# A change to a kernel

A Trainium2 kernel in raw Bass. Each change is traced through the code before it is run; then its result is given, and at the end why.

## The inputs

The reference program's inputs, by name, type and shape:

~~~text
x: float32 [32, 128, 128]
ctx_1024: float32 [32, 128, 128]
mask_BxS2_bk0: bool [32, 128]
L0_xattn_rms_scale: float32 [128]
L0_xattn_q_w: float32 [4, 128, 32]
L0_xattn_kv_w: float32 [2, 1, 128, 32]
L0_xattn_out_w: float32 [4, 32, 128]
L0_ffn_in_proj_w: float32 [384, 128]
L0_ffn_in_proj_b: float32 [384]
L0_ffn_out_w: float32 [128, 128]
L0_ffn_out_b: float32 [128]
L0_ffn_gate_w: float32 [8, 128]
L0_ffn_gate_b: float32 [8]
L0_ffn_w1: float32 [8, 512, 128]
L0_ffn_b1: float32 [8, 512]
L0_ffn_w2: float32 [8, 128, 512]
L0_ffn_b2: float32 [8, 128]
L0_ffn_ln1_g: float32 [128]
L0_ffn_ln1_b: float32 [128]
L0_ffn_ln2_g: float32 [128]
L0_ffn_ln2_b: float32 [128]
~~~

## The kernel

This version passes the check below. Parts that the changes do not touch are left out, as marked.

~~~python
from contextlib import ExitStack
import numpy as np
import concourse.bass as bass
from concourse import mybir
F32 = mybir.dt.float32
F32R = mybir.dt.float32r
BF16 = mybir.dt.bfloat16
U8 = mybir.dt.uint8
U32 = mybir.dt.uint32
ALU = mybir.AluOpType
ACT = mybir.ActivationFunctionType
AX_X = mybir.AxisListType.X
P = 128
D = 128
S = 32
T = 128
NH, HD = 4, 32
FH, FD = 16, 8
QUAD = 4
E, F, FC = 8, 512, 4
ROUTE = 17
GB = 4
NG = S // GB
CT = 16
NC = T // CT
TOK = 512
NQ = CT // 4
FILL = 2.3819763e38
EPS_LN, EPS_RMS = 1e-5, 1e-6
V_B1, V_B2, V_INB, V_G1, V_BE1, V_RMS, V_GATE, V_ROWS = 0, 32, 40, 43, 44, 45, 46, 54
def run_steps(eng, n, step):
    step(0, 0, True, False)
    with eng.Fori(0, (n - 2) // 2) as i:
        step(i * 2 + 1, 1, False, False)
        step(i * 2 + 2, 0, False, False)
    step(n - 1, (n - 1) % 2, False, True)
def build(nc, a, out):
    with ExitStack() as whole:
        def sb(name, shape, dt=F32, ctx=whole):
            return ctx.enter_context(nc.sbuf_tensor(name, shape, dt))
        def sem(name):
            return whole.enter_context(nc.semaphore(name))
        dram_res = nc.dram_tensor("residuals", [S, T, 2, D], F32, kind="Internal").ap()
# ... lines 44 to 57 left out
        psum = [whole.enter_context(nc.psum_tensor(f"bank{i}", [P, TOK], F32)) for i in range(4)]
        ps_s = whole.enter_context(nc.psum_tensor("bank_s", [P, 4, TOK], F32))
        block_a(nc, a, sem, psum, ps_s, locals())
        block_b(nc, a, out, sem, psum, ps_s, locals())
def block_a(nc, a, sem, psum, ps_s, m):
# ... lines 63 to 68 left out
    with ExitStack() as ctx:
        def sb(name, shape, dt=F32):
            return ctx.enter_context(nc.sbuf_tensor(name, shape, dt))
# ... lines 72 to 142 left out
        def seqs(tile, g):
            return tile[:, bass.ts(g, GB), :]
        def ts_of(tile, g):
            return tile[:, :, bass.ts(g, GB)].rearrange("p t s -> p s t")
        block = ctx.enter_context(nc.Block())
        @block.sync
        def _(sp):
            sp.dma_start(ident[:, :], a["ident"]).then_inc(ld_w[0], 16)
            for row, n, src in ((V_B1, 32, a["b1"].rearrange("e (c f) -> (e c) f", c=FC)), (V_B2, E, a["b2"]),
                                (V_INB, 3, a["in_b"].rearrange("(c f) -> c f", c=3)),
                                (V_G1, 1, a["ln1_g"].rearrange("(a f) -> a f", a=1)),
                                (V_BE1, 1, a["ln1_b"].rearrange("(a f) -> a f", a=1)),
                                (V_RMS, 1, a["rms"].rearrange("(a f) -> a f", a=1)), (V_GATE, E, a["gate_w"])):
                sp.dma_start(vec_rows[row:row + n, :], src).then_inc(ld_w[0], 16)
            for g in range(NG):
                if g >= 2:
                    sp.wait_ge(ld_x[g % 2], g // 2 * 32)
                sp.dma_start(seqs(x_all, g), x_g[g]).then_inc(ld_x[g % 2], 16)
                sp.dma_start(seqs(c_all, g), c_g[g]).then_inc(ld_x[g % 2], 16)
            def step(g, p, first, last):
                sp.wait_ge(src_sb, g * GB + GB)
                sp.dma_start(res_g[g], x1[:, p]).then_inc(stored[p], 16)
            run_steps(sp, NG, step)
            for p in range(2):
                sp.wait_ge(stored[p], 16 * NG // 2)
# ... lines 168 to 205 left out
            def evac_v(g, p):
                act.wait_ge(fv_ps, g + 1)
                if not isinstance(g, int) or g > 1:
                    act.wait_ge(enc_ps, g - 1)
                nc.scalar.activation(v_tok[:, p, :, :], f0[:, 0:GB * HD], ACT.Copy).then_inc(v_sb, 1)
            def evac_src(g):
                act.wait_ge(srct_ps, g + 1)
                nc.scalar.activation(src_t[:, :], r0[:, :], ACT.Copy).then_inc(srct_sb, 1)
                nc.scalar.activation(ts_of(src_all, g), r0[:, :].rearrange("p (s t) -> p s t", s=GB), ACT.Copy
                                     ).then_inc(srct_sb, 1)
            def evac_bq(g):
                act.wait_ge(bq_ps, g + 1)
                act.wait_ge(small_w, 7)
                nc.scalar.activation(ts_of(q_all, g), r0[:, :].rearrange("p (s t) -> p s t", s=GB), ACT.Identity,
                                     bias=q_bias[:, 0:1], scale=FD ** -0.5).then_inc(bq_sb, 1)
# ... lines 221 to 223 left out
            def step(g, p, first, last):
                if not first:
                    evac_src(g - 1)
                if not last:
                    norm_ctx(g + 1)
                    evac_front(g + 1)
                if not first:
                    evac_bq(g - 1)
                for h in range(NH):
                    act.wait_ge(max_sb, g * NH + h + 1)
                    if not first:
                        act.wait_ge(pt_ps, g * NH - NH + h + 1)
                        act.wait_ge(rec_sb, g * NH - NH + h + 1)
                    for b in range(GB):
                        nc.scalar.activation(probs[:, h, b, :], ps_s[:, h, b * T:(b + 1) * T], ACT.Exp,
                                             bias=neg_max[:, h, b:b + 1], accum_out=row_sum[:, h, b:b + 1]
                                             ).then_inc(exp_sb, 1)
                if not last:
                    evac_v(g + 1, 1 - p)
                for h in range(2):
                    act.wait_ge(pt_ps, g * NH + h + 1)
                    if not first:
                        act.wait_ge(enc_ps, g)
                    nc.scalar.activation(probs_t[:, h, :, :], ps_s[:, h, :], ACT.Copy).then_inc(pt_act, 1)
                act.wait_ge(enc_ps, g + 1)
                if not first:
                    act.wait_ge(op_ps, g)
                nc.scalar.activation(enc_t[:, :], r0[:, :], ACT.Copy).then_inc(enc_sb, 1)
# ... lines 252 to 255 left out
        def _(dve):
# ... lines 257 to 260 left out
            dve.wait_ge(ld_w[2], 48)
            nc.vector.tensor_scalar(rms1[:, :], vec[:, V_RMS:V_RMS + 1], 1.0, None, ALU.add).then_inc(small_w, 1)
            dve.wait_ge(small_w, 3)
            nc.vector.tensor_scalar(wq[:, :, :], wq_raw[:, :, :], rms1[:, 0:1], HD ** -0.5, ALU.mult, ALU.mult
# ... lines 265 to 281 left out
            def hold(cell):
                nc.vector.memset(held[:, cell:cell + 1], 0.0)
            def stats_in(g, p):
# ... lines 285 to 300 left out
                nc.vector.tensor_scalar(var_in[:, 0:GB], mv[:, 0:GB, 1], 1.0 + EPS_RMS, EPS_RMS * EPS_LN,
                                        ALU.mult, ALU.add).then_inc(in_var, 1)
                nc.vector.tensor_tensor(msq[:, :], mv[:, GB:, 0], mv[:, GB:, 0], ALU.mult).then_inc(in_var, 1)
                dve.wait_ge(in_var, g * 3 + 2)
# ... lines 305 to 314 left out
                def table(n):
                    return rope[:, n:n + 1, :].to_broadcast([P, GB, T])
                def cols(t):
                    return t[:, :].rearrange("p (s t) -> p s t", s=GB)
# ... lines 319 to 329 left out
            def evac_bk(g):
                dve.wait_ge(bk_ps, g + 1)
                nc.vector.tensor_scalar(ts_of(k_all, g), r0[:, :].rearrange("p (s t) -> p s t", s=GB),
                                        vec[:, V_INB + 1:V_INB + 2], None, ALU.add).then_inc(bk_sb, 1)
            def mask_of(g, p):
                nc.vector.tensor_scalar(mask_g[:, p, :], mask_u8[:, bass.ts(g, TOK)], FILL, -FILL, ALU.mult, ALU.add
                                        ).then_inc(mask_rdy, 1)
# ... lines 337 to 340 left out
            def step(g, p, first, last):
                if not last:
                    mask_of(g + 1, 1 - p)
                    stats_in(g + 1, 1 - p)
                for h in range(NH):
                    dve.wait_ge(sc_ps, g * NH + h + 1)
                    if not first:
                        dve.wait_ge(exp_sb, g * 16 - 16 + 4 * h + 4)
                    nc.vector.tensor_reduce(neg_max[:, h, :], ps_s[:, h, :].rearrange("p (s t) -> p s t", s=GB),
                                            AX_X, ALU.max, negate=True).then_inc(max_sb, 1)
                if not last:
                    norm_x(g + 1)
                    rotate(g + 1)
                if not first:
                    evac_bk(g - 1)
                for h in range(NH):
                    dve.wait_ge(exp_sb, g * 16 + 4 * h + 4)
                    if not first:
                        dve.wait_ge(prob_sb, g * NH - NH + h + 1)
                    nc.vector.reciprocal(row_rec[:, h, :], row_sum[:, h, :]).then_inc(rec_sb, 1)
                    dve.wait_ge(rec_sb, g * NH + h + 1)
                    nc.vector.tensor_tensor(probs[:, h, :, :], probs[:, h, :, :],
                                            row_rec[:, h, :].unsqueeze(2).to_broadcast([P, GB, T]), ALU.mult
                                            ).then_inc(prob_sb, 1)
                for h in range(2, NH):
                    dve.wait_ge(pt_ps, g * NH + h + 1)
                    if not first:
                        dve.wait_ge(enc_ps, g)
                    nc.vector.tensor_copy(probs_t[:, h, :, :], ps_s[:, h, :]).then_inc(pt_dve, 1)
                dve.wait_ge(op_ps, g + 1)
                if not first:
                    dve.wait_ge(stored[1 - p], g * 8 + 8 * p)
                nc.vector.tensor_tensor(x1[:, p, :, 0, :], r0[:, :].rearrange("p (s d) -> p s d", s=GB),
                                        seqs(x_all, g), ALU.add).then_inc(x1_sb, 1)
                dve.wait_ge(x1_sb, g + 1)
                if not first:
                    dve.wait_ge(mv1_s, g * GB)
                for b in range(GB):
                    nc.vector.bn_stats(stats1[:, b, :], x1[:, p, b, 0, :]).then_inc(st1, 1)
                if not first:
                    dve.wait_ge(src_sb, g * GB)
                dve.wait_ge(st1, g * GB + GB)
                hold(1)
                for b in range(GB):
                    nc.vector.bn_aggr(mv1[:, b, :], stats1[:, b, :]).then_inc(mv1_s, 1)
                dve.wait_ge(mv1_s, g * GB + GB)
                nc.vector.tensor_scalar(var1[:, :], mv1[:, :, 1], EPS_LN, None, ALU.add).then_inc(var1_s, 1)
                dve.wait_ge(rstd1_s, g + 1)
                if not first:
                    dve.wait_ge(srct_ps, g)
                for b in range(GB):
                    nc.vector.tensor_scalar(x1[:, p, b, 1, :], x1[:, p, b, 0, :], mv1[:, b, 0:1], rstd1[:, b:b + 1],
                                            ALU.subtract, ALU.mult).then_inc(src_sb, 1)
# ... lines 394 to 396 left out
        def _(pool):
            def rstd_of_inputs(g):
                pool.wait_ge(in_var, g * 3 + 3)
                if not isinstance(g, int) or g > 0:
                    pool.wait_ge(xn_sb, g * GB)
                    pool.wait_ge(mn_sb, g * GB)
                nc.gpsimd.tensor_tensor(rstd_in[:, :], var_in[:, :], neg_half[:, :], ALU.pow).then_inc(in_rstd, 1)
            def rotated(g, p):
                pool.wait_ge(rq, g * 2 + 2)
                if not isinstance(g, int) or g > 1:
                    pool.wait_ge(sc_ps, g * NH - NH)
                nc.gpsimd.tensor_tensor(q_r[:, p, :, :], q_cos[:, :].rearrange("p (s t) -> p s t", s=GB),
                                        q_sin[:, :].rearrange("p (s t) -> p s t", s=GB), ALU.add).then_inc(q_rdy, 1)
                pool.wait_ge(rk, g * 2 + 2)
                nc.gpsimd.tensor_tensor(k_r[:, p, :, :], k_cos[:, :].rearrange("p (s t) -> p s t", s=GB),
                                        k_sin[:, :].rearrange("p (s t) -> p s t", s=GB), ALU.add).then_inc(k_rdy, 1)
            pool.wait_ge(ld_w[0], 16 * 8)
            pool.wait_ge(ld_w[2], 48)
            nc.gpsimd.tensor_copy(ident_bf[:, :], ident[:, :])
            nc.gpsimd.tensor_copy(sel_bf[:, :, :], sel_f[:, :, :])
            pool.wait_ge(small_w, 2)
            rstd_of_inputs(0)
            rotated(0, 0)
            def step(g, p, first, last):
                if not last:
                    rstd_of_inputs(g + 1)
                    rotated(g + 1, 1 - p)
                pool.wait_ge(var1_s, g + 1)
                nc.gpsimd.tensor_tensor(rstd1[:, :], var1[:, :], neg_half[:, 0:GB], ALU.pow).then_inc(rstd1_s, 1)
            run_steps(pool, NG, step)
# ... lines 427 to 480 left out
            def back_transposes(g, p):
                pe.wait_ge(src_sb, g * GB + GB)
                for b in range(GB):
                    mm = nc.tensor.transpose(r0[:, b * P:(b + 1) * P], x1[:, p, b, 1, :], ident[:, :])
                mm.then_inc(srct_ps, 1)
            def back_q(g):
                pe.wait_ge(srct_sb, g * 2 + 2)
                nc.tensor.matmul(r0[:, :], proj_t[:, 0, :], src_t[:, :], start=True, stop=True).then_inc(bq_ps, 1)
            def back_k(g):
                pe.wait_ge(bq_sb, g + 1)
                nc.tensor.matmul(r0[:, :], proj_t[:, 1, :], src_t[:, :], start=True, stop=True).then_inc(bk_ps, 1)
# ... lines 492 to 494 left out
            def step(g, p, first, last):
                pe.wait_ge(mask_rdy, g + 1)
                pe.wait_ge(q_rdy, g + 1)
                pe.wait_ge(k_rdy, g + 1)
                if not first:
                    pe.wait_ge(pt_act, g * 2)
                    pe.wait_ge(pt_dve, g * 2)
                for h in range(NH):
                    rows = slice(h * HD, (h + 1) * HD)
                    for b in range(GB):
                        cols = slice(b * T, (b + 1) * T)
                        nc.tensor.matmul(ps_s[:, h, cols], ones_bf[h * HD:h * HD + 1, :],
                                         mask_g[h * HD:h * HD + 1, p, cols], start=True, stop=False)
                        mm = nc.tensor.matmul(ps_s[:, h, cols], q_r[rows, p, b, :], k_r[rows, p, b, :],
                                              start=False, stop=True)
                    mm.then_inc(sc_ps, 1)
                if not first:
                    back_transposes(g - 1, 1 - p)
                if not last:
                    front_transposes(g + 1)
                if not first:
                    back_q(g - 1)
                if not last:
                    front_q(g + 1)
                if not first:
                    back_k(g - 1)
                if not last:
                    front_kv(g + 1)
                for h in range(NH):
                    pe.wait_ge(prob_sb, g * NH + h + 1)
                    for b in range(GB):
                        mm = nc.tensor.transpose(ps_s[:, h, b * T:(b + 1) * T], probs[:, h, b, :], ident[:, :])
                    mm.then_inc(pt_ps, 1)
                pe.wait_ge(pt_act, g * 2 + 2)
                pe.wait_ge(pt_dve, g * 2 + 2)
                pe.wait_ge(v_sb, g + 1)
                if not first:
                    pe.wait_ge(bk_sb, g)
                for b in range(GB):
                    for h in range(NH):
                        mm = nc.tensor.matmul(r0[h * HD:(h + 1) * HD, b * T:(b + 1) * T], v_tok[:, p, b, :],
                                              probs_t[:, h, b, :], start=True, stop=True)
                mm.then_inc(enc_ps, 1)
                pe.wait_ge(enc_sb, g + 1)
                for b in range(GB):
                    mm = nc.tensor.matmul(r0[:, b * D:(b + 1) * D], enc_t[:, b * T:(b + 1) * T], wo_x[:, :],
                                          start=True, stop=True)
                mm.then_inc(op_ps, 1)
# ... lines 543 to 546 left out
def block_b(nc, a, out, sem, psum, ps_s, m):
# ... lines 548 to 554 left out
    with ExitStack() as ctx:
        def sb(name, shape, dt=F32):
            return ctx.enter_context(nc.sbuf_tensor(name, shape, dt))
# ... lines 558 to 568 left out
        res = sb("res", [P, 2, NQ, 2, D])
# ... lines 570 to 630 left out
        def later(g, k):
            return not isinstance(g, int) or g >= k
        @block.sync
        def _(sp):
            consts = [(quad_mask[:, :], a["quad_mask"]), (row_mask[:, :], a["row_mask"]),
                      (iota8[:, :, :], a["iota8"]),
                      (out_bias[:, :], a["out_b"].unsqueeze(0).to_broadcast([P, D])),
                      (gate_bias[:, :], a["gate_b"].unsqueeze(0).to_broadcast([P, E])),
                      (g2[:, :], a["ln2_g"].unsqueeze(0).to_broadcast([P, D])),
                      (be2[:, :], a["ln2_b"].unsqueeze(0).to_broadcast([P, D]))]
            assert len(consts) == 7
            def load_q(c, p):
                if later(c, 2):
                    sp.wait_ge(sc_ps, c * 4 - 4)
                sp.dma_start(q_c[:, p], q_all[:, bass.ts(c, CT), :]).then_inc(ld_q[p], 16)
            def load_res(c, p):
                for j in range(4):
                    sp.dma_start(res[j * S:(j + 1) * S, p, :, :, :].rearrange("s q two d -> s q (two d)"),
                                 res_c[c, j]).then_inc(ld_r[p], 16)
            def store(c, p):
                sp.wait_ge(of_sb, c + 1)
                for j in range(4):
                    sp.dma_start(out_c[c, j], res[j * S:(j + 1) * S, p, :, 0, :]).then_inc(sent, 16)
            for dst, src in consts:
                sp.dma_start(dst, src).then_inc(ld_c, 16)
            for c in range(2):
                load_q(c, c)
                load_res(c, c)
            with sp.Fori(0, (NC - 2) // 2) as i:
                for p in range(2):
                    load_q(i * 2 + (p + 2), p)
                    store(i * 2 + p, p)
                    sp.wait_ge(sent, (i * 2 + (p + 1)) * 64)
                    load_res(i * 2 + (p + 2), p)
            store(NC - 2, 0)
            store(NC - 1, 1)
            sp.wait_ge(sent, 64 * NC)
        @block.scalar
        def _(act):
            def exps(c, groups=range(4)):
                for g in groups:
                    act.wait_ge(sub_sb, c * 4 + g + 1)
                    nc.scalar.activation(ex[:, g, :], ex[:, g, :], ACT.Exp).then_inc(ex_sb, 1)
            def probs(c):
                for g in range(2):
                    act.wait_ge(pt_ps, c * 4 + g + 1)
                    if later(c, 1):
                        act.wait_ge(av_ps, c)
                    nc.scalar.activation(ex_t[:, g, :], ps_s[:, g, :], ACT.Copy).then_inc(pt_act, 1)
            def context(c):
                act.wait_ge(ct_ps, c + 1)
                if later(c, 1):
                    act.wait_ge(o_ps, c)
                nc.scalar.activation(ctx_t[:, :], ps_s[:, 1, :], ACT.Identity, bias=vec[:, V_INB + 2:V_INB + 3]
                                     ).then_inc(ct_sb, 1)
            def tokens(c, p):
                act.wait_ge(tt_ps, c + 1)
                if later(c, 2):
                    act.wait_ge(h_rdy, c * 32 - 32)
                nc.scalar.activation(tok_hi[:, p, :], ps_s[:, 3, :], ACT.Identity, bias=vec[:, V_BE1:V_BE1 + 1],
                                     scale=vec[:, V_G1:V_G1 + 1]).then_inc(thi_sb, 1)
            def route_exp(c):
                act.wait_ge(gap_sb, c + 1)
                nc.scalar.activation(gap_e[:, :], gap[:, :], ACT.Exp).then_inc(route_e, 1)
            def combine(c, p):
                act.wait_ge(cmb_ps, c + 1)
                if later(c, 2):
                    act.wait_ge(cb_ps, c * 8 - 7)
                nc.scalar.activation(comb_t[:, p, :], a_ps[0:3 * E, :].bitcast(BF16)[:, 0:TOK], ACT.Copy
                                     ).then_inc(cmb_sb, 1)
            def weights(c, e):
                act.wait_ge(cb_ps, c * 8 + e + 1)
                if later(c, 1) or e >= 2:
                    act.wait_ge(term_sb, c * 8 + e - 1)
                nc.scalar.activation(comb_b[:, e % 2, :], a_ps[:, :], ACT.Copy).then_inc(cb_sb, 1)
            def relus(c, e, half):
                for f in (2 * half, 2 * half + 1):
                    act.wait_ge(h_rdy, c * 32 + e * 4 + f + 1)
                    if later(c, 1) or e >= 2:
                        act.wait_ge(y_rdy, c * 8 + e - 1)
                    nc.scalar.activation(hid[:, e % 2, f, :], h_ps[f % 2][:, :], ACT.Relu,
                                         bias=vec[:, V_B1 + e * FC + f:V_B1 + e * FC + f + 1]).then_inc(h_sb, 1)
            exps(0)
            probs(0)
            context(0)
            tokens(0, 0)
            route_exp(0)
            def step(c, p, first, last):
                for e in range(E):
                    relus(c, e, 0)
                    if e:
                        weights(c, e - 1)
                    if e == 2 and not last:
                        exps(c + 1, (0, 1))
                    relus(c, e, 1)
                    if e == 0:
                        combine(c, p)
                    if last:
                        continue
                    if e == 2:
                        exps(c + 1, (2, 3))
                    if e == 3:
                        probs(c + 1)
                    if e == 4:
                        context(c + 1)
                    if e == 6:
                        tokens(c + 1, 1 - p)
                weights(c, E - 1)
                if not last:
                    route_exp(c + 1)
            run_steps(act, NC, step)
        @block.vector
        def _(dve):
            dve.wait_ge(ld_c, 112)
            def hold(cell):
                nc.vector.memset(held[:, cell:cell + 1], 0.0)
            def keys(c):
                if later(c, 1):
                    dve.wait_ge(sc_ps, c * 4)
                for h in range(QUAD):
                    nc.vector.tensor_scalar(k_bd[:, :, h, :], k_all[:, bass.ts(c, CT), :], quad_mask[:, h:h + 1], None,
                                            ALU.mult).then_inc(kbd_rdy, 1)
            def repeat_tokens(c):
                if later(c, 1):
                    dve.wait_ge(v_ps, c * 4)
                nc.vector.tensor_copy(s_c[:, :, :, :], src_all[:, bass.ts(c, CT), :].unsqueeze(2).to_broadcast(
                    [P, CT, 4, S])).then_inc(s_rdy, 1)
            def values(c):
                mask = row_mask[:, :].unsqueeze(1).unsqueeze(3).to_broadcast([P, 16, QUAD, FD])
                for q in range(NQ):
                    dve.wait_ge(v_ps, c * 4 + q + 1)
                    if later(c, 1):
                        dve.wait_ge(av_ps, c)
                    nc.vector.tensor_tensor(
                        v_bd[:, q * 4:q * 4 + 4, :, :, :].rearrange("p t g h d -> p (t g) h d"),
                        ps_s[:, q, :].rearrange("p (n h d) -> p n h d", h=QUAD, d=FD), mask, ALU.mult
                    ).then_inc(v_rdy, 1)
            def softmax_in(c, groups=range(4)):
                for g in groups:
                    dve.wait_ge(sc_ps, c * 4 + g + 1)
                    if later(c, 1):
                        dve.wait_ge(sub_sb, c * 4 - 4 + g + 1)
                        dve.wait_ge(pt_ps, c * 4 - 4 + g + 1)
                    v = ps_s[:, g, :].rearrange("p (r s) -> p r s", s=S)
                    nc.vector.tensor_reduce(neg_max[:, g, :], v, AX_X, ALU.max, negate=True).then_inc(mx_sb, 1)
                    dve.wait_ge(mx_sb, c * 4 + g + 1)
                    nc.vector.tensor_tensor(ex[:, g, :].rearrange("p (r s) -> p r s", s=S), v,
                                            neg_max[:, g, :].unsqueeze(2).to_broadcast([P, 16, S]), ALU.add
                                            ).then_inc(sub_sb, 1)
            def sums(c):
                if later(c, 1):
                    dve.wait_ge(rec_sb, c)
                for g in range(4):
                    dve.wait_ge(ex_sb, c * 4 + g + 1)
                    nc.vector.tensor_reduce(row_sum[:, g, :], ex[:, g, :].rearrange("p (r s) -> p r s", s=S),
                                            AX_X, ALU.add).then_inc(sum_sb, 1)
                dve.wait_ge(sum_sb, c * 4 + 4)
                if later(c, 1):
                    dve.wait_ge(ctx_sb, c * 4)
                nc.vector.reciprocal(row_rec[:, :, :], row_sum[:, :, :]).then_inc(rec_sb, 1)
            def probs(c):
                for g in range(2, 4):
                    dve.wait_ge(pt_ps, c * 4 + g + 1)
                    if later(c, 1):
                        dve.wait_ge(av_ps, c)
                    nc.vector.tensor_copy(ex_t[:, g, :], ps_s[:, g, :]).then_inc(pt_dve, 1)
            def context(c):
                dve.wait_ge(av_ps, c + 1)
                dve.wait_ge(rec_sb, c + 1)
                if later(c, 1):
                    dve.wait_ge(ct_ps, c)
                for g in range(4):
                    cols = slice(g * 32, g * 32 + 32)
                    nc.vector.tensor_tensor(
                        ctx_tok[:, :, cols].rearrange("p q (h d) -> p q h d", h=QUAD),
                        ps_s[:, 0, :].rearrange("p (q n) -> p q n", q=NQ)[:, :, cols].rearrange(
                            "p q (h d) -> p q h d", h=QUAD),
                        row_rec[:, g, :].rearrange("p (q h) -> p q h", q=NQ).unsqueeze(3).to_broadcast(
                            [P, NQ, QUAD, FD]), ALU.mult).then_inc(ctx_sb, 1)
            def norm1(c, p):
                dve.wait_ge(o_ps, c + 1)
                dve.wait_ge(bias_in, c + 1)
                y_in = res[:, p, :, 1, :]
                nc.vector.tensor_tensor(y_in, ps_s[:, 2, :].rearrange("p (q d) -> p q d", q=NQ),
                                        res[:, p, :, 1, :], ALU.add).then_inc(yin_sb, 1)
                dve.wait_ge(yin_sb, c + 1)
                if later(c, 1):
                    dve.wait_ge(mv2_s, c * 4)
                    dve.wait_ge(yh_sb, c * 4)
                for q in range(NQ):
                    nc.vector.bn_stats(stats[:, q, :], y_in[:, q, :]).then_inc(st2, 1)
                dve.wait_ge(st2, c * 4 + 4)
                hold(2)
                for q in range(NQ):
                    nc.vector.bn_aggr(mv[:, q, :], stats[:, q, :]).then_inc(mv2_s, 1)
                dve.wait_ge(mv2_s, c * 4 + 4)
                nc.vector.tensor_scalar(var[:, :], mv[:, :, 1], EPS_LN, None, ALU.add).then_inc(var2_s, 1)
                dve.wait_ge(rstd2_s, c + 1)
                if later(c, 1):
                    dve.wait_ge(tt_ps, c)
                for q in range(NQ):
                    nc.vector.tensor_scalar(y_hat[:, q, :], y_in[:, q, :], mv[:, q, 0:1], rstd[:, q:q + 1],
                                            ALU.subtract, ALU.mult).then_inc(yh_sb, 1)
            def tokens(c, p):
                dve.wait_ge(tt_ps, c + 1)
                if later(c, 2):
                    dve.wait_ge(z_sb, c - 1)
                dve.wait_ge(thi_sb, c + 1)
                nc.vector.tensor_scalar(tok_t[:, p, :], ps_s[:, 3, :], vec[:, V_G1:V_G1 + 1], vec[:, V_BE1:V_BE1 + 1],
                                        ALU.mult, ALU.add).then_inc(tok_sb, 1)
                dve.wait_ge(tok_sb, c + 1)
                if later(c, 2):
                    dve.wait_ge(h_rdy, c * 32 - 32)
                nc.vector.tensor_tensor(tok_lo[:, p, :], tok_t[:, p, :], tok_hi[:, p, :].bitcast(F32), ALU.subtract
                                        ).then_inc(tlo_sb, 1)
            def routing(c):
                n = [0]
                def link(ins):
                    n[0] += 1
                    ins.then_inc(route, 1)
                    dve.wait_ge(route, c * ROUTE + n[0])
                dve.wait_ge(g_ps, c + 1)
                link(nc.vector.tensor_tensor(logit[:, :, :], ps_s[:, 0, 0:NQ * E].rearrange("p (q e) -> p q e", q=NQ),
                                             gate_bias[:, :].unsqueeze(1).to_broadcast([P, NQ, E]), ALU.add))
                hold(4)
                for q in range(NQ):
                    ins = nc.vector.max(top[:, q, :], logit[:, q, :])
                link(ins)
                nc.vector.tensor_tensor(gap[:, :], top[:, :, 1], top[:, :, 0], ALU.subtract).then_inc(gap_sb, 1)
                for q in range(NQ):
                    ins = nc.vector.max_index(top_i[:, q, :], top[:, q, :], logit[:, q, :])
                link(ins)
                link(nc.vector.tensor_copy(top_f[:, :, :], top_i[:, :, 0:2]))
                dve.wait_ge(route_e, c + 1)
                link(nc.vector.tensor_scalar(wt_den[:, :], gap_e[:, :], 1.0, None, ALU.add))
                link(nc.vector.reciprocal(wt[:, :, 0], wt_den[:, :]))
                link(nc.vector.tensor_tensor(wt[:, :, 1], wt[:, :, 0], gap_e[:, :], ALU.mult))
                for k in range(2):
                    link(nc.vector.tensor_tensor(pick[:, k, :, :], iota8[:, :, :],
                                                 top_f[:, :, k:k + 1].to_broadcast([P, NQ, E]), ALU.is_equal))
                for k in range(2):
                    link(nc.vector.tensor_tensor(pick[:, k, :, :], pick[:, k, :, :],
                                                 wt[:, :, k:k + 1].to_broadcast([P, NQ, E]), ALU.mult))
                link(nc.vector.tensor_tensor(comb[:, :, :], pick[:, 0, :, :], pick[:, 1, :, :], ALU.add))
                if later(c, 1):
                    dve.wait_ge(cmb_ps, c)
                link(nc.vector.tensor_copy(part_bf[:, :, 0, :], comb[:, :, :]))
                link(nc.vector.tensor_tensor(rest[:, 0, :, :], comb[:, :, :], part_bf[:, :, 0, :], ALU.subtract))
                link(nc.vector.tensor_copy(part_bf[:, :, 1, :], rest[:, 0, :, :]))
                link(nc.vector.tensor_tensor(rest[:, 1, :, :], rest[:, 0, :, :], part_bf[:, :, 1, :], ALU.subtract))
                link(nc.vector.tensor_copy(part_bf[:, :, 2, :], rest[:, 1, :, :]))
                assert n[0] == ROUTE
            def weigh(c, e, p):
                dve.wait_ge(y_rdy, c * E + e + 1)
                dve.wait_ge(cb_sb, c * E + e + 1)
                if e == 0:
                    pass
                elif e >= 3:
                    dve.wait_ge(acc_sb, c * (E - 1) + e - 2)
                elif later(c, 1):
                    dve.wait_ge(acc_sb, c * (E - 1))
                dst = acc[:, p, :] if e == 0 else term[:, e % 2, :]
                nc.vector.scalar_tensor_tensor(dst, y_ps[:, :], vec[:, V_B2 + e:V_B2 + e + 1], comb_b[:, e % 2, :],
                                               ALU.add, ALU.mult).then_inc(term_sb, 1)
            def finish(c, p):
                dve.wait_ge(z_ps, c + 1)
                z = a_ps[:, :].rearrange("p (q d) -> p q d", q=NQ)
                for q in range(NQ):
                    nc.vector.bn_stats(stats3[:, q, :], z[:, q, :]).then_inc(st3, 1)
                dve.wait_ge(st3, c * NQ + NQ)
                hold(3)
                for q in range(NQ):
                    nc.vector.bn_aggr(mv3[:, q, :], stats3[:, q, :]).then_inc(mv3_s, 1)
                dve.wait_ge(mv3_s, c * NQ + NQ)
                nc.vector.tensor_scalar(var3[:, :], mv3[:, :, 1], EPS_LN, None, ALU.add).then_inc(var3_s, 1)
                dve.wait_ge(rstd3_s, c + 1)
                for q in range(NQ):
                    nc.vector.tensor_scalar(o_hat[:, q, :], z[:, q, :], mv3[:, q, 0:1], rstd3[:, q:q + 1],
                                            ALU.subtract, ALU.mult).then_inc(oh_sb, 1)
                dve.wait_ge(oh_sb, c * NQ + NQ)
                nc.vector.tensor_tensor(o_hat[:, :, :], o_hat[:, :, :], g2[:, :].unsqueeze(1).to_broadcast([P, NQ, D]),
                                        ALU.mult).then_inc(om_sb, 1)
                dve.wait_ge(om_sb, c + 1)
                dve.wait_ge(x1b_sb, c + 1)
                nc.vector.tensor_tensor(res[:, p, :, 0, :], o_hat[:, :, :], res[:, p, :, 0, :], ALU.add
                                        ).then_inc(of_sb, 1)
            repeat_tokens(0)
            keys(0)
            values(0)
            softmax_in(0)
            sums(0)
            probs(0)
            context(0)
            norm1(0, 0)
            tokens(0, 0)
            routing(0)
            def step(c, p, first, last):
                if not last:
                    repeat_tokens(c + 1)
                    keys(c + 1)
                    values(c + 1)
                    softmax_in(c + 1, (0, 1))
                weigh(c, 0, p)
                if not last:
                    softmax_in(c + 1, (2, 3))
                weigh(c, 1, p)
                if not first:
                    finish(c - 1, 1 - p)
                if not last:
                    sums(c + 1)
                weigh(c, 2, p)
                if not last:
                    probs(c + 1)
                weigh(c, 3, p)
                if not last:
                    context(c + 1)
                weigh(c, 4, p)
                if not last:
                    norm1(c + 1, 1 - p)
                weigh(c, 5, p)
                if not last:
                    tokens(c + 1, 1 - p)
                weigh(c, 6, p)
                if not last:
                    routing(c + 1)
                weigh(c, 7, p)
            run_steps(dve, NC, step)
            finish(NC - 1, 1)
        @block.gpsimd
        def _(pool):
            pool.wait_ge(ld_c, 112)
            def biases(c, p):
                pool.wait_ge(ld_r[p], c * 32 + (64 - 32 * p))
                nc.gpsimd.tensor_tensor(res[:, p, :, 1, :], res[:, p, :, 1, :],
                                        out_bias[:, :].unsqueeze(1).to_broadcast([P, NQ, D]), ALU.add
                                        ).then_inc(bias_in, 1)
                nc.gpsimd.tensor_tensor(res[:, p, :, 0, :], res[:, p, :, 0, :],
                                        be2[:, :].unsqueeze(1).to_broadcast([P, NQ, D]), ALU.add).then_inc(x1b_sb, 1)
            def rstd_1(c):
                pool.wait_ge(var2_s, c + 1)
                if later(c, 1):
                    pool.wait_ge(yh_sb, c * NQ)
                nc.gpsimd.tensor_tensor(rstd[:, :], var[:, :], neg_half[:, 0:NQ], ALU.pow).then_inc(rstd2_s, 1)
            def rstd_2(c):
                pool.wait_ge(var3_s, c + 1)
                nc.gpsimd.tensor_tensor(rstd3[:, :], var3[:, :], neg_half[:, 0:NQ], ALU.pow).then_inc(rstd3_s, 1)
            def add(c, e, p):
                pool.wait_ge(term_sb, c * E + e + 1)
                if later(c, 1) or e > 1:
                    pool.wait_ge(acc_sb, c * (E - 1) + e - 1)
                nc.gpsimd.tensor_tensor(acc[:, p, :], acc[:, p, :], term[:, e % 2, :], ALU.add).then_inc(acc_sb, 1)
            def residual(c, p):
                pool.wait_ge(acc_sb, (c + 1) * (E - 1))
                nc.gpsimd.tensor_tensor(acc[:, p, :], acc[:, p, :], tok_t[:, p, :], ALU.add).then_inc(z_sb, 1)
            biases(0, 0)
            rstd_1(0)
            def step(c, p, first, last):
                if not first:
                    rstd_2(c - 1)
                add(c, 1, p)
                add(c, 2, p)
                if not last:
                    biases(c + 1, 1 - p)
                add(c, 3, p)
                if not last:
                    rstd_1(c + 1)
                for e in range(4, E):
                    add(c, e, p)
                residual(c, p)
            run_steps(pool, NC, step)
            rstd_2(NC - 1)
        @block.tensor
        def _(pe):
            pe.wait_ge(ld_c, 112)
            def values(c):
                pe.wait_ge(s_rdy, c + 1)
                if later(c, 1):
                    pe.wait_ge(route, c * ROUTE - ROUTE + 1)
                for q in range(NQ):
                    for j in range(4):
                        mm = nc.tensor.matmul(ps_s[:, q, j * P:(j + 1) * P], s_c[:, q * 4 + j, :, :], proj_t[:, 2, :],
                                              start=True, stop=True)
                    mm.then_inc(v_ps, 1)
            def scores_wait(c, p):
                pe.wait_ge(ld_q[p], c * 8 + (16 - 8 * p))
                pe.wait_ge(kbd_rdy, c * QUAD + QUAD)
                pe.wait_ge(v_rdy, c * 4 + 4)
            def scores(c, p, q):
                for g in range(4):
                    rows = slice(g * 32, g * 32 + 32)
                    for j in range(4):
                        t = q * 4 + j
                        mm = nc.tensor.matmul(ps_s[j * S:(j + 1) * S, g, q * P:(q + 1) * P], q_c[rows, p, t, :],
                                              k_bd[rows, t, :, :], start=True, stop=True)
                    if q == NQ - 1:
                        mm.then_inc(sc_ps, 1)
            def probs(c, groups=range(4)):
                for g in groups:
                    pe.wait_ge(ex_sb, c * 4 + g + 1)
                    for q in range(NQ):
                        mm = nc.tensor.transpose(ps_s[:, g, q * P:(q + 1) * P], ex[:, g, q * P:(q + 1) * P], ident[:, :])
                    mm.then_inc(pt_ps, 1)
            def attend(c):
                pe.wait_ge(pt_act, c * 2 + 2)
                pe.wait_ge(pt_dve, c * 2 + 2)
                for q in range(NQ):
                    for g in range(4):
                        for j in range(4):
                            o = q * P + g * 32
                            mm = nc.tensor.matmul(ps_s[j * S:(j + 1) * S, 0, o:o + 32],
                                                  ex_t[:, g, q * P + j * S:q * P + (j + 1) * S],
                                                  v_bd[:, q * 4 + j, g, :, :], start=True, stop=True)
                mm.then_inc(av_ps, 1)
            def turn(bank, tile, done):
                for q in range(NQ):
                    mm = nc.tensor.transpose(bank[:, q * P:(q + 1) * P], tile[:, q, :], ident[:, :])
                mm.then_inc(done, 1)
            def context(c):
                pe.wait_ge(ctx_sb, c * 4 + 4)
                turn(ps_s[:, 1, :], ctx_tok, ct_ps)
            def out_proj(c):
                pe.wait_ge(ct_sb, c + 1)
                for q in range(NQ):
                    mm = nc.tensor.matmul(ps_s[:, 2, q * D:(q + 1) * D], ctx_t[:, q * P:(q + 1) * P], proj_t[:, 3, :],
                                          start=True, stop=True)
                mm.then_inc(o_ps, 1)
            def tokens(c):
                pe.wait_ge(yh_sb, c * NQ + NQ)
                turn(ps_s[:, 3, :], y_hat, tt_ps)
            def gate(c, p):
                pe.wait_ge(tok_sb, c + 1)
                for q in range(NQ):
                    mm = nc.tensor.matmul(ps_s[:, 0, q * E:(q + 1) * E], tok_t[:, p, q * P:(q + 1) * P],
                                          vec[:, V_GATE:V_GATE + E], start=True, stop=True)
                mm.then_inc(g_ps, 1)
            def combine(c):
                pe.wait_ge(route, c * ROUTE + ROUTE)
                if later(c, 1):
                    pe.wait_ge(cb_sb, c * E)
                dst = a_ps[0:3 * E, :].bitcast(BF16)
                for q in range(NQ):
                    mm = nc.tensor.transpose(dst[:, q * P:(q + 1) * P],
                                             part_bf[:, q, :, :].rearrange("p k e -> p (k e)"), ident_bf[:, :])
                mm.then_inc(cmb_ps, 1)
            def weights(c, e, p):
                if e == 0:
                    pe.wait_ge(cmb_sb, c + 1)
                else:
                    pe.wait_ge(cb_sb, c * E + e)
                if e == 2 and later(c, 1):
                    pe.wait_ge(oh_sb, c * NQ)
                nc.tensor.matmul(a_ps[:, :], sel_bf[:, e, :], comb_t[:, p, :], start=True, stop=True).then_inc(cb_ps, 1)
            def hidden(c, e, p, half, before_last=None):
                if e == 0 and half == 0:
                    pe.wait_ge(thi_sb, c + 1)
                    pe.wait_ge(tlo_sb, c + 1)
                for f in (2 * half, 2 * half + 1):
                    n = e * FC + f
                    if later(c, 1) or n >= 2:
                        pe.wait_ge(h_sb, c * E * FC + n - 1)
                    cols = slice(n * P, (n + 1) * P)
                    dst = h_ps[f % 2][:, :]
                    nc.tensor.matmul(dst, w1_hi[:, cols], tok_hi[:, p, :], start=True, stop=False)
                    nc.tensor.matmul(dst, w1_hi[:, cols], tok_lo[:, p, :], start=False, stop=False)
                    if f % 2 and before_last:
                        before_last()
                    nc.tensor.matmul(dst, w1_lo[:, cols], tok_hi[:, p, :], start=False, stop=True).then_inc(h_rdy, 1)
            def expert_out(c, e, half):
                if half == 0 and (later(c, 1) or e):
                    pe.wait_ge(term_sb, c * E + e)
                for f in (2 * half, 2 * half + 1):
                    n = e * FC + f
                    pe.wait_ge(h_sb, c * E * FC + n + 1)
                    mm = nc.tensor.matmul(y_ps[:, :], w2_t[:, n, :], hid[:, e % 2, f, :],
                                          start=(f == 0), stop=(f == FC - 1))
                if half:
                    mm.then_inc(y_rdy, 1)
            def sums(c, p):
                pe.wait_ge(z_sb, c + 1)
                pe.wait_ge(cb_sb, c * E + E + 2)
                for q in range(NQ):
                    mm = nc.tensor.transpose(a_ps[:, q * P:(q + 1) * P], acc[:, p, q * P:(q + 1) * P], ident[:, :])
                mm.then_inc(z_ps, 1)
            values(0)
            scores_wait(0, 0)
            for q in range(NQ):
                scores(0, 0, q)
            probs(0)
            attend(0)
            context(0)
            out_proj(0)
            tokens(0)
            gate(0, 0)
            def step(c, p, first, last):
                hidden(c, 0, p, 0)
                if not last:
                    values(c + 1)
                hidden(c, 0, p, 1)
                combine(c)
                ahead = {
                    (1, 0): lambda: scores(c + 1, 1 - p, 0), (1, 1): lambda: scores(c + 1, 1 - p, 1),
                    (1, 2): lambda: scores(c + 1, 1 - p, 2), (1, 3): lambda: scores(c + 1, 1 - p, 3),
                    (3, 0): lambda: probs(c + 1, (0, 1)), (3, 2): lambda: probs(c + 1, (2, 3)),
                    (4, 0): lambda: attend(c + 1), (4, 3): lambda: context(c + 1), (5, 1): lambda: out_proj(c + 1),
                    (6, 2): lambda: tokens(c + 1), (7, 3): lambda: gate(c + 1, 1 - p)}
                def next_chunk(e, place):
                    if (e, place) in ahead and not last:
                        ahead[e, place]()
                for e in range(1, E):
                    hidden(c, e, p, 0, (lambda: scores_wait(c + 1, 1 - p)) if e == 1 and not last else None)
                    weights(c, e - 1, p)
                    next_chunk(e, 0)
                    expert_out(c, e - 1, 0)
                    next_chunk(e, 1)
                    hidden(c, e, p, 1)
                    next_chunk(e, 2)
                    expert_out(c, e - 1, 1)
                    if e == 2 and not first:
                        sums(c - 1, 1 - p)
                    next_chunk(e, 3)
                weights(c, E - 1, p)
                expert_out(c, E - 1, 0)
                expert_out(c, E - 1, 1)
            run_steps(pe, NC, step)
            pe.wait_ge(z_sb, NC)
            pe.wait_ge(cb_sb, NC * E)
            for q in range(NQ):
                mm = nc.tensor.transpose(a_ps[:, q * P:(q + 1) * P], acc[:, 1, q * P:(q + 1) * P], ident[:, :])
            mm.then_inc(z_ps, 1)
_NAMES = {
    "x": "x", "ctx": "ctx_1024", "mask": "mask_BxS2_bk0", "rms": "L0_xattn_rms_scale", "q_w": "L0_xattn_q_w",
    "kv_w": "L0_xattn_kv_w", "wo_x": "L0_xattn_out_w", "in_w": "L0_ffn_in_proj_w", "in_b": "L0_ffn_in_proj_b",
    "out_w": "L0_ffn_out_w", "out_b": "L0_ffn_out_b", "gate_w": "L0_ffn_gate_w", "gate_b": "L0_ffn_gate_b",
    "w1": "L0_ffn_w1", "b1": "L0_ffn_b1", "w2": "L0_ffn_w2", "b2": "L0_ffn_b2", "ln1_g": "L0_ffn_ln1_g",
    "ln1_b": "L0_ffn_ln1_b", "ln2_g": "L0_ffn_ln2_g", "ln2_b": "L0_ffn_ln2_b",
}
def constants():
    half = HD // 2
    scale = np.float32(10000.0) ** (np.float32(2.0 / HD) * np.arange(half, dtype=np.float32))
    rope = np.zeros((4, P, T), np.float32)
    for n, first in ((0, T), (2, 0)):
        angle = (np.arange(first, first + T, dtype=np.float32)[:, None] / scale).T
        cos, sin = np.cos(angle), np.sin(angle)
        rope[n] = np.tile(np.concatenate([cos, cos]), (NH, 1))
        rope[n + 1] = np.tile(np.concatenate([-sin, sin]), (NH, 1))
# ... lines 1176 to 1186 left out
def kernel(**inputs):
# ... lines 1188 to 1192 left out
    for name, array in {**given, **constants()}.items():
        arrays[f"in_{name}"] = array
        args[name] = nc.dram_tensor(f"in_{name}", array.shape, mybir.dt.from_np(array.dtype), kind="ExternalInput").ap()
    out = nc.dram_tensor("out_x", [S, T, D], F32, kind="ExternalOutput").ap()
# ... lines 1197 to 1200 left out
~~~

## The check

Each version is built for the chip and then run in the instruction-level simulator with its race detector on. The run must end, and the outputs must be finite and agree with the reference within bounds. A version can fail by a data race, a semaphore race, a deadlock, NaN or inf, wrong values, a read of memory that it has not written, or a refusal by the build. The simulator fills memory that was never written with NaN and refuses most reads of bytes that still belong to an earlier tile.

## Change 1, to the kernel above

~~~diff
--- before.py
+++ after.py
@@ -718,11 +718,15 @@
             def step(c, p, first, last):
                 for e in range(E):
                     relus(c, e, 0)
+                    if e == 2 and not last:
+                        exps(c + 1, (0, 1))
+                    if e == 5 and not last:
+                        context(c + 1)
+                    relus(c, e, 1)
                     if e:
                         weights(c, e - 1)
-                    if e == 2 and not last:
-                        exps(c + 1, (0, 1))
-                    relus(c, e, 1)
+                    elif not first:
+                        weights(c - 1, E - 1)
                     if e == 0:
                         combine(c, p)
                     if last:
@@ -731,14 +735,12 @@
                         exps(c + 1, (2, 3))
                     if e == 3:
                         probs(c + 1)
-                    if e == 4:
-                        context(c + 1)
                     if e == 6:
                         tokens(c + 1, 1 - p)
-                weights(c, E - 1)
-                if not last:
-                    route_exp(c + 1)
+                    if e == 7:
+                        route_exp(c + 1)
             run_steps(act, NC, step)
+            weights(NC - 1, E - 1)
         @block.vector
         def _(dve):
             dve.wait_ge(ld_c, 112)
@@ -825,6 +827,8 @@
                     nc.vector.bn_aggr(mv[:, q, :], stats[:, q, :]).then_inc(mv2_s, 1)
                 dve.wait_ge(mv2_s, c * 4 + 4)
                 nc.vector.tensor_scalar(var[:, :], mv[:, :, 1], EPS_LN, None, ALU.add).then_inc(var2_s, 1)
+            def normed1(c, p):
+                y_in = res[:, p, :, 1, :]
                 dve.wait_ge(rstd2_s, c + 1)
                 if later(c, 1):
                     dve.wait_ge(tt_ps, c)
@@ -922,6 +926,7 @@
             probs(0)
             context(0)
             norm1(0, 0)
+            normed1(0, 0)
             tokens(0, 0)
             routing(0)
             def step(c, p, first, last):
@@ -929,10 +934,11 @@
                     repeat_tokens(c + 1)
                     keys(c + 1)
                     values(c + 1)
-                    softmax_in(c + 1, (0, 1))
+                if not first:
+                    weigh(c - 1, 7, 1 - p)
                 weigh(c, 0, p)
                 if not last:
-                    softmax_in(c + 1, (2, 3))
+                    softmax_in(c + 1)
                 weigh(c, 1, p)
                 if not first:
                     finish(c - 1, 1 - p)
@@ -941,20 +947,20 @@
                 weigh(c, 2, p)
                 if not last:
                     probs(c + 1)
+                    context(c + 1)
                 weigh(c, 3, p)
                 if not last:
-                    context(c + 1)
+                    norm1(c + 1, 1 - p)
                 weigh(c, 4, p)
                 if not last:
-                    norm1(c + 1, 1 - p)
+                    normed1(c + 1, 1 - p)
+                    tokens(c + 1, 1 - p)
                 weigh(c, 5, p)
                 if not last:
-                    tokens(c + 1, 1 - p)
+                    routing(c + 1)
                 weigh(c, 6, p)
-                if not last:
-                    routing(c + 1)
-                weigh(c, 7, p)
             run_steps(dve, NC, step)
+            weigh(NC - 1, E - 1, 1)
             finish(NC - 1, 1)
         @block.gpsimd
         def _(pool):
@@ -986,18 +992,22 @@
             rstd_1(0)
             def step(c, p, first, last):
                 if not first:
+                    add(c - 1, E - 1, 1 - p)
+                    residual(c - 1, 1 - p)
+                add(c, 1, p)
+                if not first:
                     rstd_2(c - 1)
-                add(c, 1, p)
                 add(c, 2, p)
                 if not last:
                     biases(c + 1, 1 - p)
                 add(c, 3, p)
                 if not last:
                     rstd_1(c + 1)
-                for e in range(4, E):
+                for e in range(4, E - 1):
                     add(c, e, p)
-                residual(c, p)
             run_steps(pool, NC, step)
+            add(NC - 1, E - 1, 1)
+            residual(NC - 1, 1)
             rstd_2(NC - 1)
         @block.tensor
         def _(pe):
@@ -1122,36 +1132,37 @@
             tokens(0)
             gate(0, 0)
             def step(c, p, first, last):
-                hidden(c, 0, p, 0)
-                if not last:
-                    values(c + 1)
-                hidden(c, 0, p, 1)
-                combine(c)
                 ahead = {
+                    (0, 1): lambda: values(c + 1),
                     (1, 0): lambda: scores(c + 1, 1 - p, 0), (1, 1): lambda: scores(c + 1, 1 - p, 1),
                     (1, 2): lambda: scores(c + 1, 1 - p, 2), (1, 3): lambda: scores(c + 1, 1 - p, 3),
                     (3, 0): lambda: probs(c + 1, (0, 1)), (3, 2): lambda: probs(c + 1, (2, 3)),
-                    (4, 0): lambda: attend(c + 1), (4, 3): lambda: context(c + 1), (5, 1): lambda: out_proj(c + 1),
-                    (6, 2): lambda: tokens(c + 1), (7, 3): lambda: gate(c + 1, 1 - p)}
+                    (4, 1): lambda: attend(c + 1), (5, 0): lambda: context(c + 1), (5, 2): lambda: out_proj(c + 1),
+                    (6, 2): lambda: tokens(c + 1), (7, 0): lambda: gate(c + 1, 1 - p)}
                 def next_chunk(e, place):
                     if (e, place) in ahead and not last:
                         ahead[e, place]()
-                for e in range(1, E):
+                for e in range(E):
+                    before = (c, e - 1, p) if e else (c - 1, E - 1, 1 - p)
                     hidden(c, e, p, 0, (lambda: scores_wait(c + 1, 1 - p)) if e == 1 and not last else None)
-                    weights(c, e - 1, p)
                     next_chunk(e, 0)
-                    expert_out(c, e - 1, 0)
+                    if e or not first:
+                        expert_out(before[0], before[1], 0)
                     next_chunk(e, 1)
                     hidden(c, e, p, 1)
                     next_chunk(e, 2)
-                    expert_out(c, e - 1, 1)
+                    if e or not first:
+                        weights(*before)
+                        expert_out(before[0], before[1], 1)
+                    if e == 0:
+                        combine(c)
                     if e == 2 and not first:
                         sums(c - 1, 1 - p)
                     next_chunk(e, 3)
-                weights(c, E - 1, p)
-                expert_out(c, E - 1, 0)
-                expert_out(c, E - 1, 1)
             run_steps(pe, NC, step)
+            expert_out(NC - 1, E - 1, 0)
+            weights(NC - 1, E - 1, (NC - 1) % 2)
+            expert_out(NC - 1, E - 1, 1)
             pe.wait_ge(z_sb, NC)
             pe.wait_ge(cb_sb, NC * E)
             for q in range(NQ):
~~~

### Trace

**Step 1. Hunks in order, all in block_b.**
- ACT step: `exps(c + 1, (0, 1))` stays before the second relu half. `context(c + 1)` moves to e=5 between halves. `weights` follows the second half, with `weights(c - 1, E - 1)` at e=0 and a tail after the loop. `route_exp` moves inside e=7.
- DVE: `norm1` is split; `normed1` takes the `rstd2_s` and `tt_ps` waits and the `y_hat` writes. `weigh(c, 7)` moves into step c+1. `softmax_in` becomes one call after weigh 0. `context`, `norm1`, `tokens` and `routing` each come one slot earlier.
- Pool: `add(c,7)` and `residual(c)` move to step c+1, and `rstd_2(c-1)` follows `add(c,1)`.
- PE: expert 7's output and weights move to e=0 of step c+1. `weights` follows `hidden` half 1; `attend`, `context`, `out_proj` and `gate` change place.

**Step 2. Bank `a_ps` on PE.** The order in a middle step c is W(c-1,7), combine(c), W(c,0), W(c,1), sums(c-1), W(c,2).
- W(c-1,7) waits `cb_sb` ≥ 8(c-1)+7, so W6 is evacuated.
- combine(c) waits `cb_sb, c * E`; at c=1 that is 8, the evacuation of W(0,7). ACT issues `weights(c - 1, E - 1)` before `combine(c, p)`, so the value arrives.
- W(c,0) waits `cmb_sb, c + 1`, and W(c,1) waits `cb_sb` 8c+1.
- sums(c-1) waits `cb_sb` 8(c-1)+10 = 8c+2, after W(c,1) is evacuated.
- W(c,2) waits `oh_sb, c * NQ`, so `finish(c-1)` has read z.

Every change of owner of this bank has its wait.

**Step 3. `comb_b`, `comb_t`, `term`, `acc`.** Does delayed expert 7 collide with expert 0 or 1 of the next chunk?
- ACT W(c-1,7) writes `comb_b[1]` after `term_sb` ≥ 8(c-1)+6, which is weigh 5, that half's last reader. W(c,1) writes it after `term_sb` ≥ 8c, which is weigh(c-1,7).
- PE W(c-1,7) reads `comb_t[1-p]`; combine(c) writes `comb_t[p]`.
- weigh(c-1,7) writes `term[1]` after `acc_sb` ≥ 7(c-1)+5, which is add 5. weigh(c,1) and weigh(c,2) wait `acc_sb` ≥ 7c, which is add(c-1,7).
- weigh(c,0) takes no wait and writes `acc[p]`, last read by sums(c-2). DVE passed `z_ps` for that chunk in `finish(c-2)` during step c-1. Pool is then on `acc[1-p]`.

No collision.

**Step 4. `y_ps`, `hid`, `h_ps`.** X(c-1,7,0) waits `term_sb` 8c-1, which is weigh 6, DVE's last act in step c-1. X(c,0,0) waits `term_sb` 8c, which is weigh(c-1,7). relus(c,0) needs `y_rdy` 8c-1, meaning X(c-1,6), finished at e=7 of the previous step. relus(c,1) needs 8c, from X(c-1,7,1) at e=0. `hidden` still waits for relu n-2. Between the two halves of X only other banks are written, so the accumulation group in `y_ps` survives.

**Step 5. Deadlock through e=0 to e=2.** DVE starts with values(c+1), waiting `v_ps`. PE `values(c+1)` comes after X(c-1,7,0), which needs only weigh(c-1,6), already done. H(c,0,1), W(c-1,7) and X(c-1,7,1) need ACT only, so weigh(c-1,7) can run. X(c,0,0) then passes; scores finish at (1,3); weigh 0 needs X(c,0,1) and ACT W0, both earlier in their queues. `softmax_in` needs `sc_ps` only. ACT's exps(0,1) sit after R(2,0) and need `sub_sb`, so they pass. weigh 1 follows X(c,1,1) and ACT W1. add(c,1) lets pool reach `rstd_2(c-1)`, which `finish(c-1)` wants straight after weigh 1. sums(c-1) needs `z_sb` c from residual(c-1), at the head of pool's step.

**Step 6. e=3 to e=5.** DVE `probs` comes after weigh 2, whose X(c,2,1) follows W2, which needs `oh_sb`; `finish` came earlier. DVE `context` waits `av_ps`: PE attend at (4,1) comes after X(c,3,0), needing weigh 2, which precedes `probs`. ACT `probs` follows W2. PE context (5,0) needs `ctx_sb`, which DVE issues before weigh 3. ACT `context` before R(5,1) needs only `ct_ps`. out_proj (5,2) comes after X(c,4,0), which needs weigh 3, and `norm1` sits after weigh 3. `bias_in` needs `biases(c+1)`, after add(c,2), on data SP loads once `finish(c-1)` is stored. Every one precedes its waiter.

**Step 7. e=6 and e=7.** Could `tokens` before weigh 5 close a cycle?
- PE tokens (6,2) lies behind X(c,5,0), which needs weigh 4, before `normed1`. `rstd_1` follows add(c,3), needing weigh 3.
- DVE `tokens` waits `thi_sb`; ACT `tokens` follows W5, which needs `term_sb` 8c+4 (weigh 3) and PE W5 behind PE tokens. None needs weigh 5.
- gate (7,0) needs `tok_sb`. X(c,6,0) needs weigh 5, placed before `routing`.
- `routing` waits `route_e`; ACT `route_exp` lies after R(7,1) and W6. H(7,1) is behind X(c,6,0), and ACT W6 needs weigh 4.

There is no cycle: `routing` completes before weigh 6, and nothing it waits for requires weigh 6.

**Step 8. Banks of `ps_s`, and tokens.** gate writes bank 0 after DVE's context reads, which PE awaited through `ctx_sb`. context writes bank 1 after `pt_act`; out_proj and tokens write banks 2 and 3 after `pt_dve`. ACT and DVE both read bank 3, but DVE first has `dve.wait_ge(thi_sb, c + 1)`. values(c+1) follows H(c,0,0), which waited `thi_sb`, and waits `route` 17c+1, the logit read. `tok_t[1-p]` is rewritten by tokens(c+1) after `z_sb` ≥ c, exactly residual(c-1), now in step c.

**Step 9. The split norm.** `normed1` redefines `y_in`. `mv` was awaited through `mv2_s` before the split, and `rstd2_s` is still awaited. Only weigh 4 lies between, and it touches none of these.

**Step 10. Ends.** At c=0, `elif not first`, `if e or not first` and the pool and DVE guards skip expert 7. Chunk 15 is drained by X(15,7,0), W(15,7) with p=1, X(15,7,1); ACT `weights(NC - 1, E - 1)`; `weigh(NC - 1, E - 1, 1)`; add and residual. PE then meets `z_sb` 16 and `cb_sb` 128, and `finish(15)` gets `z_ps` 16 and the last `rstd_2`. All per-chunk totals are unchanged, and each moved increment keeps its order on its own engine.

**Step 11. Weighing.** The tile declarations and bank aliases of block_b are partly left out; the change adds no new name among them. The riskiest access is combine(c) writing `a_ps` just after W(c-1,7), closed by `pe.wait_ge(cb_sb, c * E)`. The riskiest order is tokens before weigh 5, closed in step 7. The forecast is a pass.

Verdict before the run: it passes the check (chance of passing: 90 in 100).

### Result

The version passed the check.

## Why change 1 passed

A near version deadlocked:

~~~text
DeadlockException: Deadlock detected!
simulate(): machine quiescent with 40 timeline(s) still parked — deadlock:
  core 0 I-2148: parked on SemWait { wait: SyncWait { sync_type: semaphore, id: 201, ant_name: Some("cb_ps"), wait_mode: sem_ge_imm, wait_value: Some(5), wait_reg: None }, receive_overhead_ns: 4 }
  core 0 I-3030: parked on SemWait { wait: SyncWait { sync_type: semaphore, id: 182, ant_name: Some("b_o_ps"), wait_mode: sem_ge_imm, wait_value: Some(2), wait_reg: None }, receive_overhead_ns: 11 }
[cut]
~~~

From that version to this one:

~~~diff
--- before.py
+++ after.py
@@ -721,4 +721,6 @@
                     if e == 2 and not last:
                         exps(c + 1, (0, 1))
+                    if e == 5 and not last:
+                        context(c + 1)
                     relus(c, e, 1)
                     if e:
@@ -734,6 +736,4 @@
                     if e == 3:
                         probs(c + 1)
-                    if e == 5:
-                        context(c + 1)
                     if e == 6:
                         tokens(c + 1, 1 - p)
~~~

The tightest place is chunk c, e=5. On PE, `(5, 2): lambda: out_proj(c + 1)` now runs before `weights(*before)`, which issues W(c,4). `out_proj` waits `ct_sb`, so ACT must run `context(c + 1)` before it blocks on `cb_ps` for W(c,4).

The passing version does this: `if e == 5 and not last: context(c + 1)` stands before `relus(c, e, 1)` and `weights(c, e - 1)`. Its `ct_ps` comes from PE `(5, 0)`, right after the first half of hidden 5. H(c,5,1), which lies before `out_proj`, needs relus only up to n=21, given by `relus(c, 5, 0)`.

The near version put `context` after `weights`. ACT then waits for W(c,4), PE waits for `ct_sb`, and each stands behind the other. The message fits c=0: `cb_ps` value 5 is `c * 8 + e + 1` with e=4. `b_o_ps` value 2 is likely DVE's `dve.wait_ge(o_ps, c + 1)` in `norm1(1, 1)`, starved of `out_proj(1)`. PE's own wait is not among the printed lines. The rule, in-order queues whose waits form a cycle, comes from the code and the message.

On a chip. No chip run of this version is shown, and a pass in the simulator leaves that open.

The trace in hindsight. The forecast was right. Steps 5 to 7 decided it, but step 6 did not test `ct_sb` against W(c,4), the tight order.

Step 3, "takes no wait": `weigh(c, 0)` waits `y_rdy` and `cb_sb` at 8c+1; only the `acc_sb` wait is absent.

Step 5, "DVE starts with values(c+1)": `repeat_tokens` and `keys` come first. "needs only `weigh(c-1,6)`": X(c-1,7,0) also waits `h_sb` for n=28 and n=29, met by `relus(c-1, 7, 0)` on ACT in step c-1. "needs `sc_ps` only": `softmax_in(c+1)` also waits `sub_sb` and `pt_ps` of chunk c, both met earlier, and its own `mx_sb`.

Step 6, "needs only `ct_ps`": `context(c+1)` also waits `o_ps` c+1, met by `out_proj(c)`.

Step 10 is wrong in its numbers: `NC = T // CT` is 128 // 16 = 8, so the last chunk is 7, not 15, and the final waits are `z_sb` 8, `cb_sb` 64 and `z_ps` 8. The order of the drain that it gives holds.

Step 11 noted the left-out declarations; the pass settles that doubt for the simulator only.

To carry over. When work is moved between in-order engine queues, for each pair of engines list what each one waits for ahead of the increment the other needs, here `ct_sb` against `cb_ps`, and check that the two waits do not stand behind each other.
